# A change to a kernel

A Trainium2 kernel in raw Bass. Each change is traced through the code before it is run; then its result is given, and at the end why.

## The inputs

From the reference program:

~~~python
kernel_name = 'mk_gnn_preln_d4_gnn_r16_4f8170'
~~~

The reference program's inputs, by name, type and shape:

~~~text
x: float32 [625, 512]
src: int32 [20000]
dst: int32 [20000]
edge_attr_4: float32 [20000, 4]
edge_attr_64: float32 [20000, 64]
edge_attr_8: float32 [20000, 8]
edge_type_8: int32 [20000]
edge_weight: float32 [20000]
L0_gnn_W: float32 [512, 1024]
L0_gnn_b: float32 [512]
L1_gnn_basis0: float32 [4, 512, 512]
L1_gnn_comp0: float32 [8, 4]
L1_gnn_bias0: float32 [512]
L1_gnn_loop0: float32 [512, 512]
L1_gnn_basis1: float32 [4, 512, 512]
L1_gnn_comp1: float32 [8, 4]
L1_gnn_bias1: float32 [512]
L1_gnn_loop1: float32 [512, 512]
L2_gnn_W_up0: float32 [128, 128]
L2_gnn_W_up1: float32 [128, 128]
L2_gnn_W_mlp1: float32 [8, 64]
L2_gnn_W_mlp2: float32 [64, 64]
L2_gnn_W_mlp3: float32 [64, 64]
L2_gnn_W_mlp4: float32 [64, 512]
L2_gnn_W_out0: float32 [256, 128]
L2_gnn_W_out1: float32 [256, 128]
L3_gnn_W1: float32 [1088, 512]
L3_gnn_b1: float32 [512]
L3_gnn_W2: float32 [512, 512]
L3_gnn_b2: float32 [512]
L3_gnn_W3: float32 [1024, 512]
L3_gnn_b3: float32 [512]
L3_gnn_W4: float32 [512, 512]
L3_gnn_b4: float32 [512]
L3_gnn_gamma: float32 [512]
L3_gnn_beta: float32 [512]
~~~

## The kernel

This version passes the check below. Parts that the changes do not touch are left out, as marked.

~~~python
import numpy as np
import concourse.bass as bass
from concourse import mybir
from contextlib import ExitStack
FP32 = mybir.dt.float32
BF16 = mybir.dt.bfloat16
FP16 = mybir.dt.float16
I32 = mybir.dt.int32
U32 = mybir.dt.uint32
ALU = mybir.AluOpType
ACT = mybir.ActivationFunctionType
AX = mybir.AxisListType
P = 128
NODES, D, EDGES = 625, 512, 20000
NB, BN = 5, 125
EP = 125
EC = EDGES // EP
TG = 4
SG = TG * P
TH = TG // 2
HG = TH * P
RING = 4
NH = (EDGES + NB * (HG - 1)) // HG
NG = -(-NH // 2)
NH = 2 * NG
NT = NG * TG
RECORD = 80
A64, A8, SMALL, SRC, DST = 0, 64, 72, 77, 78
Y, WEIGHT = 0, 4
RELS, BASES = 8, 4
MUL, HID = 128, 64
CELL = 16
BUCKETS = NB * (P // CELL)
PAIR = 2 * P
NI = (EDGES + NB * (PAIR - 1)) // PAIR + NB * (P // CELL - 1)
NI += (2 - NI) % 4
# ... lines 37 to 44 stand in the diff
NAMED = 0x3F80
SILU_2MOM = 1.679177
EPS = 1e-5
LIMIT = 20.0
LOG_SCALE = 0.75 * 2.0 ** -64
# ... lines 50 to 55 left out
    def sb(self, name, shape, dt=FP32, ctx=None):
        return (ctx or self.keep).enter_context(self.nc.sbuf_tensor(name, shape, dt))
def constants(pg):
    nc = pg.nc
    pg.iota_free = pg.sb("iota_free", [P, P])
    pg.iota_src = pg.sb("iota_src", [P, PW], FP16)
    pg.iota_lane = pg.sb("iota_lane", [P, PT], BF16)
    pg.iota16 = pg.sb("iota16", [P, P], BF16)
    pg.lane_no = pg.sb("lane_no", [P, 1])
    pg.ident = pg.sb("ident", [P, P])
    pg.ones = pg.sb("ones", [P, P])
    pg.ident16 = pg.sb("ident16", [P, P], BF16)
    pg.before = pg.sb("before", [P, P])
    pg.ones16 = pg.sb("ones16", [P, 1], BF16)
    pg.ln2 = pg.sb("ln2", [P, 1])
    pg.log_bias = pg.sb("log_bias", [P, 1])
    pg.share_bias = pg.sb("share_bias", [P, 1])
    pg.record = pg.sb("slot_record", [P, NT, 4])
    pg.src_row = pg.sb("src_row", [P, NT], U32)
    pg.dst_in_block = pg.sb("dst_in_block", [P, NT])
    pg.block_of_tile = pg.sb("block_of_tile", [P, NT])
    pg.block_of_half = pg.sb("block_of_half", [1, NH], I32)
    pg.slot_row = pg.sb("slot_row", [EP, EC], U32)
    pg.x = pg.sb("x", [BN, NB, D])
    pg.x_stats = pg.sb("x_stats", [BN, NB, 6])
    pg.h_room = pg.sb("h", [P, NB, D])
    pg.h = pg.h_room[0:BN, :, :]
    pg.hT = pg.sb("hT", [P, D // P, NODES])
    pg.iota_twice = pg.hT[:, :, :].rearrange("p f n -> p (f n)")[:, PT:2 * PT].bitcast(BF16)\
        .rearrange("p (t j) -> p t j", j=2)
    pg.sorted = nc.dram_tensor("sorted_records", [NT * P, RECORD], FP32).ap()
    pg.pair_keep, pg.pair_once = ExitStack(), ExitStack()
    pg.pairs = pg.sb("pairs", [P, NB, COEFS + 1, PW], ctx=pg.pair_keep)
    pg.edge_record = pg.sb("edge_record", [P, LANDED, RECORD], ctx=pg.pair_keep)
    pg.last_ends = pg.sb("last_ends", [EP, EARLY - FIRST, 2], ctx=pg.pair_keep)
    pg.pair_src = pg.sb("pair_src", [P, PT], ctx=pg.pair_once)
    pg.pair_cell = pg.sb("pair_cell", [P, PT, CELL], BF16, pg.pair_once)
    pg.pair_high = pg.sb("pair_high", [P, PT, COEFS + 1], BF16, pg.pair_once)
    pg.pair_rest = pg.sb("pair_rest", [P, PT, COEFS], FP16, pg.pair_once)
    pg.pair_lane = pg.sb("pair_lane", [EP, EC], BF16, pg.pair_once)
    pg.pair_tile = pg.sb("pair_tile", [EP, EC], BF16, pg.pair_once)
    pg.key_part = pg.sb("key_part", [EP, 2, EC], FP16, pg.pair_once)
    pg.weight_part = pg.sb("weight_part", [EP, 3, EC], ctx=pg.pair_once)
    pg.weight_16 = pg.sb("edge_weight_16", [EP, 2, EC], BF16, pg.pair_once)
    pg.late_ends = pg.sb("late_ends", [EP, FIRST, 2], ctx=pg.pair_once)
    pg.column_of_item = pg.sb("column_of_item", [1, NI], I32, pg.pair_once)
    room = pg.pairs[:, :, :, :].rearrange("p s n d -> p (s n d)")
    late, rank, empty = (EC - EARLY) * RECORD, EC * BUCKETS, NT * RECORD // 5
    pg.late_record = room[0:EP, 0:late].rearrange("p (j r) -> p j r", r=RECORD)
    pg.bucket_rank = room[0:EP, late:late + rank].rearrange("p (b j) -> p b j", j=EC)
    pg.blank = room[:, late + rank:late + rank + empty]
    halves = room[0:EP, late + rank + empty:late + rank + empty + rank].bitcast(BF16)
    pg.first_in_row = halves[:, 0:rank].rearrange("p (b j) -> p b j", j=EC)
    pg.bucket_mine = halves[:, rank:2 * rank].rearrange("p (b j) -> p b j", j=EC)
    used = late + rank + empty + rank
    pg.bucket_slot = room[0:EP, used:used + rank].rearrange("p (b j) -> p b j", b=BUCKETS)
    pg.emptied = pg.keep.enter_context(nc.semaphore("emptied"))
    pg.x_in = pg.keep.enter_context(nc.semaphore("x_in"))
    pg.record_in = pg.keep.enter_context(nc.semaphore("late_record_in"))
    pg.scattered = pg.keep.enter_context(nc.semaphore("record_scattered"))
    pg.late_scattered = pg.keep.enter_context(nc.semaphore("late_record_scattered"))
    pg.arrived = [pg.keep.enter_context(nc.semaphore(f"arrived{b}")) for b in range(RING * TG)]
    pg.landed = [0] * (RING * TG)
    with nc.semaphore("filled") as filled, nc.Block() as block:
        @block.gpsimd
        def _(pool):
            nc.gpsimd.iota(pg.iota_free[:, :], [[1, P]], base=0, channel_multiplier=0,
# ... lines 123 to 144 left out
def place_edges(pg):
    nc = pg.nc
    with ExitStack() as ctx:
# ... lines 148 to 165 left out
        halves = pg.sb("halves", [P, NB], ctx=ctx)
# ... lines 167 to 181 left out
        row_ps = ctx.enter_context(nc.psum_tensor("row_ps", [P, 512], FP32))
        table_ps = ctx.enter_context(nc.psum_tensor("table_ps", [P, 512], FP32))
        sem = {n: ctx.enter_context(nc.semaphore(n)) for n in
# ... lines 185 to 188 left out
        def over_buckets(x, buckets):
            return x.rearrange("p (a j) -> p a j", a=1).broadcast_to([EP, buckets, EC])
        def over_j(x):
            return x.rearrange("p (b a) -> p b a", a=1).broadcast_to([EP, x.shape[1], EC])
        @block.sync
        def _(sp):
# ... lines 195 to 197 left out
            sp.dma_start(pg.edge_record[0:EP, 0:EARLY, :], records[:, 0:EARLY, :]).then_inc(sem["record_in"], 16)
            sp.dma_start(late[:, :, :], records[:, EARLY:EC, :]).then_inc(sem["record_in"], 16)
# ... lines 200 to 232 left out
        def _(act):
# ... lines 234 to 243 left out
            nc.scalar.copy(rel[:, :], ints[:, 2, :]).then_inc(sem["ints_read"], 1)
            act.wait_ge(sem["record_in"], 32)
            nc.scalar.copy(weight[:, 0:EARLY], pg.edge_record[0:EP, 0:EARLY, SMALL + WEIGHT])
            nc.scalar.copy(weight[:, EARLY:EC], late[:, :, SMALL + WEIGHT]).then_inc(sem["weight_read"], 1)
            act.wait_ge(sem["weight_read"], 1)
            for n in range(2):
# ... lines 250 to 252 left out
                nc.scalar.copy(weight_16[:, n, :], rest[:, :]).then_inc(sem["weight_rounded"], 1)
                act.wait_ge(sem["weight_rounded"], n + 1)
                nc.scalar.copy(pg.weight_part[:, n, :], weight_16[:, n, :]).then_inc(sem["weight_part"], 1)
# ... lines 256 to 269 left out
        def _(dve):
# ... lines 271 to 319 left out
            nc.vector.tensor_tensor(half_past[:, :, :],
                                    half_no[:, :].rearrange("p (a h) -> p a h", a=1).broadcast_to([P, NB - 1, NH]),
                                    last_half[:, 0:NB - 1].rearrange("p (b a) -> p b a", a=1)
                                    .broadcast_to([P, NB - 1, NH]), ALU.is_ge).then_inc(sem["half_compared"], 1)
# ... lines 324 to 343 left out
            nc.vector.tensor_reduce(bucket_of[:, :], reached[:, :], AX.X, ALU.add).then_inc(sem["tables_made"], 1)
# ... lines 345 to 374 left out
def order_pairs(pg):
    nc = pg.nc
    names_ps = pg.pair_once.enter_context(nc.psum_tensor("pair_names_ps", [P, 512], FP32))
    pg.names = names_ps[:, :].bitcast(BF16)[:, 0:PW]
    x_mv = pg.sb("x_mv", [BN, NB, 2], ctx=pg.pair_once)
    x_sd = pg.sb("x_sd", [BN, NB], ctx=pg.pair_once)
    pg.x_rs = pg.sb("x_rs", [BN, NB], ctx=pg.pair_once)
    pg.x_nmr = pg.sb("x_nmr", [BN, NB], ctx=pg.pair_once)
    with ExitStack() as ctx:
# ... lines 384 to 388 left out
        HOTS = pairs.shape[1] - (3 * P + PT) * BATCH
# ... lines 390 to 396 left out
        room = pg.h_room[:, :, :].rearrange("p b d -> p (b d)")
# ... lines 398 to 406 left out
        pg.minus_src = room_T[:, PT * COEFS:PT * (COEFS + 1)]
# ... lines 408 to 417 left out
        lanes_hot, keys_hot, weights_hot, rests_hot, free, zeroed, placed, comp_in, chain = (
            ctx.enter_context(nc.semaphore(n)) for n in (
                "pair_lanes_hot", "pair_keys_hot", "pair_weights_hot", "pair_rests_hot", "pair_hot_free", "pair_zeroed", "pair_placed",
                "pair_comp_in", "pair_chain"))
        names_made, masks_made, terms_made, terms_read, coefs_made, high_early, high_late = (
            ctx.enter_context(nc.semaphore(f"pair_{n}")) for n in (
# ... lines 424 to 428 left out
        x_chain, x_var, x_root = (ctx.enter_context(nc.semaphore(f"x_{n}")) for n in ("chain", "var", "root"))
# ... lines 430 to 481 left out
        def _(act):
# ... lines 483 to 499 left out
            for k, r in enumerate(RELS_IN_ORDER):
# ... lines 501 to 508 left out
                if k == RELS - 3:
                    act.wait_ge(coefs_made, 1)
                    nc.scalar.copy(pg.pair_high[:, :, 0:2], early_coefs(0)).then_inc(high_early, 1)
            act.wait_ge(x_var, 1)
            nc.scalar.sqrt(x_sd[:, :], x_sd[:, :]).then_inc(x_root, 1)
            for m in range(2):
                act.wait_ge(terms_read, 2 * (RELS - 1) + m + 1)
                nc.scalar.copy(pg.pair_high[:, :, BASES + 2 * m:BASES + 2 * m + 2], later_coefs(m)).then_inc(high_late, 1)
            act.wait_ge(coefs_made, 2)
            nc.scalar.copy(pg.pair_high[:, :, 2:4], early_coefs(1)).then_inc(high_early, 1)
        @block.vector
        def _(dve):
# ... lines 521 to 527 left out
            def numbers(size):
# ... lines 529 to 552 left out
            nc.vector.tensor_copy(named[:, :, :], named_i[:, :].bitcast(FP32).rearrange("p (b a) -> p b a", a=1)
                                  .broadcast_to([P, NB, P])).then_inc(names_made, 1)
# ... lines 555 to 622 left out
def scatter_records(pg, columns):
    for j in columns:
        pg.nc.gpsimd.indirect_dma_start(
            out=pg.sorted, out_offset=bass.IndirectOffsetOnAxis(ap=pg.slot_row[:, j:j + 1], axis=0),
            in_=pg.edge_record[0:EP, j % EARLY, :], in_offset=None).then_inc(
                pg.scattered if j < EARLY else pg.late_scattered, 16)
# ... lines 629 to 636 left out
def build_pairs(pg):
    nc = pg.nc
    ROUND, DVE_TURN = 4, 3
    with ExitStack() as ctx:
# ... lines 641 to 646 left out
        first_hot, off_made, second_hot, cells_made, used, added = (
            ctx.enter_context(nc.semaphore(f"pairs_{n}"))
# ... lines 649 to 651 left out
        def _(sp):
            sp.wait_ge(pg.scattered, 16 * FIRST)
            late_records(pg, sp, 0, FIRST)
        @block.tensor
        def _(pe):
            pe.sem_inc(used, 2)
            def products(g, h, turn, second):
                pe.wait_ge(cells_made, g + 1)
                pe.wait_ge(added, g + 1)
                for k in range(2):
# ... lines 662 to 665 left out
                    for sb in range(NB):
                        hot = src_hot[:, h, k, sb * P:(sb + 1) * P]
# ... lines 668 to 694 left out
        def _(act):
            act.sem_inc(second_hot, 1)
            def operand(g, h, second):
                act.wait_ge(second_hot, second)
                nc.scalar.activation(src_off[:, :], pg.iota_src[:, :], ACT.Abs,
                                     bias=pg.minus_src[:, bass.ds(2 * g + 1, 1)]).then_inc(off_made, 1)
# ... lines 701 to 722 left out
            def add(g, h):
                at = nc.vector.value_load(pg.column_of_item[0:1, bass.ds(g, 1)], min_val=0,
                                          max_val=(BUCKETS - 1) * CELL)
                dve.wait_ge(used, g + 3)
                dve.wait_ge(added, g + 2)
                into = pg.pairs[:, :, :, bass.ds(at, CELL)]
                nc.vector.tensor_tensor(into, into, ps[h][:, 0:NB, 0:(COEFS + 1) * CELL]
                                        .rearrange("p s (n d) -> p s n d", d=CELL), ALU.add).then_inc(added, 1)
# ... lines 731 to 740 left out
def gather_sems(pg, ctx, tag, ring=2):
    nc = pg.nc
    sems = {n: ctx.enter_context(nc.semaphore(f"{tag}_{n}")) for n in ("idx_copied", "gather_free", "passed")}
    sems["arrived"] = pg.arrived
    sems["before"] = list(pg.landed)
# ... lines 746 to 748 left out
def normalize(pg, tag, columns=None, sp_work=None, pool_work=None, pe_work=None, halves=False, room=None, stats=None):
    nc = pg.nc
    with ExitStack() as ctx:
        given = stats is not None
        if not given:
            stats = pg.sb(f"{tag}_stats", [BN, NB, 6], ctx=ctx)
# ... lines 755 to 759 left out
        chain, var, root, scaled, normed, turned, high_made, taken = (
            ctx.enter_context(nc.semaphore(f"{tag}_{n}"))
# ... lines 762 to 764 left out
        def _(dve):
# ... lines 766 to 782 left out
            if not halves:
                for b in range(NB):
                    dve.wait_ge(turned, b + 1)
# ... lines 786 to 794 left out
        def _(act):
# ... lines 796 to 803 left out
            if halves:
                for b in range(NB):
                    act.wait_ge(turned, b + 1)
                    nc.scalar.copy(hT_parts(pg)[:, 0, :, nodes_of(b)], ps[b % 2][:, :, 0:BN]).then_inc(high_made, 1)
# ... lines 808 to 819 left out
        def _(pe):
            if pe_work is not None:
                pe_work(pe)
            for b in range(NB):
# ... lines 824 to 829 left out
                last.then_inc(turned, 1)
# ... lines 831 to 843 left out
UT = 2 * TG
class ConvLoad:
    def __init__(self, pg, ctx):
        self.full = pg.sb("conv_w", [P, 4, D], ctx=ctx)
        self.w_in, self.w_split = (ctx.enter_context(pg.nc.semaphore(f"conv_{n}")) for n in ("w_in", "w_split"))
class ConvRoom:
    def __init__(self, pg, ctx, load):
# ... lines 851 to 856 left out
        self.w_high, self.w_read, self.bias_in = (
            ctx.enter_context(nc.semaphore(f"conv_{n}")) for n in ("w_high", "w_read", "bias_in"))
# ... lines 859 to 864 left out
def conv_weight_high(pg, room, act, m):
# ... lines 866 to 868 left out
    pg.nc.scalar.copy(room.parts[:, m % 2, 0, :, :], room.full[:, :, :]).then_inc(room.w_high, 1)
# ... lines 870 to 883 left out
def layer0(pg, conv, stats):
    nc = pg.nc
    with ExitStack() as ctx:
# ... lines 887 to 892 left out
        count_ps = ctx.enter_context(nc.psum_tensor("count_ps", [P, D], FP32))
        bias_in, counted, made, scaled, turned, high, low, out_made, added, biased, split, chain = (
            ctx.enter_context(nc.semaphore(f"first_{n}")) for n in (
                "bias_in", "counted", "made", "scaled", "turned", "high", "low", "out_made", "added", "biased",
                "split", "chain"))
        w_in, counts_early, counts_late, h_low, high_turned, h_turned, h_high, h_taken = (
            ctx.enter_context(nc.semaphore(f"first_{n}")) for n in (
                "w_in", "counts_early", "counts_late", "h_low", "high_turned", "h_turned", "h_high", "h_taken"))
        w_rest_in = ctx.enter_context(nc.semaphore("first_w_rest_in"))
# ... lines 902 to 905 left out
        mean_ps = [ctx.enter_context(nc.psum_tensor(f"mean_ps{n}", [P, D], FP32)) for n in range(2)]
        turn_ps = [ctx.enter_context(nc.psum_tensor(f"mean_turn{n}", [P, 4, P], FP32)) for n in range(2)]
        out_ps = [ctx.enter_context(nc.psum_tensor(f"first_out{n}", [P, D], FP32)) for n in range(2)]
# ... lines 909 to 922 left out
        def _(pe):
# ... lines 924 to 974 left out
            for b in range(NB):
# ... lines 976 to 985 left out
                last.then_inc(turned, 1)
                product(b)
        @block.scalar
        def _(act):
            for b in range(NB):
                act.wait_ge(high_turned, b + 1)
                nc.scalar.copy(hT[:, 0, :, nodes_of(b)], high_ps[b % 2][:, :, 0:BN]).then_inc(h_high, 1)
            for b in range(NB):
                act.wait_ge(turned, b + 1)
                if b >= 1:
                    act.wait_ge(out_made, b)
                nc.scalar.copy(totalT[:, 0, :, :], turn_ps[b % 2][:, :, 0:BN]).then_inc(high, 1)
        @block.gpsimd
        def _(pool):
# ... lines 1000 to 1009 stand in the diff
            def link(ins):
                done[0] += 1
                ins.then_inc(chain, 1)
                dve.wait_ge(chain, done[0])
# ... lines 1014 to 1017 left out
            def scale(b):
                dve.wait_ge(made, b + 1)
                if b >= 1:
                    dve.wait_ge(turned, b)
# ... lines 1022 to 1027 left out
            def add(b):
                dve.wait_ge(out_made, b + 1)
                dve.wait_ge(biased, b + 1)
                nc.vector.tensor_tensor(pg.x[:, b, :], pg.x[:, b, :], out_ps[b % 2][0:BN, :], ALU.add).then_inc(added, 1)
                dve.wait_ge(added, b + 1)
                nc.vector.bn_stats(out=stats[:, b, :], in_=pg.x[:, b, :])
# ... lines 1034 to 1057 left out
def relation_conv(pg, c, room, stats):
    nc = pg.nc
    UNITS = NT // UT
# ... lines 1061 to 1063 left out
    SETS = -(-NT // 16)
    FIRST_WEIGHT = c * (BASES + 1)
    with ExitStack() as ctx:
        mixed, bias, hT = room.mixed, room.bias[:, c, :], hT_parts(pg)
        out_ps = [ctx.enter_context(nc.psum_tensor(f"rc{c}_out{b}", [P, D], FP32)) for b in range(NB)]
        mix_ps = [ctx.enter_context(nc.psum_tensor(f"rc{c}_mix{n}", [P, D], FP32)) for n in range(2)]
        ends_named = ctx.enter_context(nc.semaphore(f"rc{c}_ends_named"))
        mix_made, mix_high, mix_taken, mix_read, out_made, chain, h_made, turned_h, h_high, h_taken = (
            ctx.enter_context(nc.semaphore(f"rc{c}_{n}")) for n in
            ("mix_made", "mix_high", "mix_taken", "mix_read", "out_made", "chain", "h_made", "turned_h", "h_high",
             "h_taken"))
        if c == 1:
# ... lines 1076 to 1078 left out
            place = pg.sb("place", [P, NT], ctx=ctx)
            filled = pg.sb("filled_slot", [P, NT], ctx=ctx)
# ... lines 1081 to 1083 left out
            halves = h_room[:, size:size + UT * P].bitcast(BF16)
            parts = halves[:, 0:UT * P].rearrange("p (t n a) -> p t n a", t=UT, n=2)
            turned = halves[:, UT * P:2 * UT * P]
            small_turned = room.spare[:, :, 0:D].rearrange("p n (s e) -> p n s e", e=P)
            attr_ps = ctx.enter_context(nc.psum_tensor("attr_ps", [P, 4, P], FP32))
            halves_ps = attr_ps[:, :, :].rearrange("p f e -> p (f e)").bitcast(BF16)
            high_made, low_made, turned_made, turned_taken, stored, chunk_read, small_made, small_taken, small_stored = (
                ctx.enter_context(nc.semaphore(f"attr_{n}")) for n in (
                    "high_made", "low_made", "turned_made", "turned_taken", "stored", "chunk_read", "small_made", "small_taken",
                    "small_stored"))
            landed = [ctx.enter_context(nc.semaphore(f"attr_landed{n}")) for n in range(2)]
# ... lines 1095 to 1103 left out
        def _(sp):
# ... lines 1105 to 1111 left out
            if c == 0:
                for m in range(1, BASES + 2):
                    load_conv_weight(pg, room, sp, m)
                    if m == 2:
                        sp.wait_ge(pg.scattered, 16 * EARLY)
                        late_records(pg, sp, FIRST, EARLY)
            else:
                load_conv_weight(pg, room, sp, FIRST_WEIGHT + 1)
                sp.wait_ge(pg.late_scattered, 16 * (EC - EARLY))
# ... lines 1121 to 1123 left out
                for u in range(UNITS):
                    sp.wait_ge(turned_taken, u + 1)
                    sp.dma_start(pg.attr_parts[2 * u:2 * u + 2, :, :].rearrange("g r e -> r g e"),
                                 turned[:, :].rearrange("p (g e) -> p g e", g=2)).then_inc(stored, 16)
# ... lines 1128 to 1132 left out
                    sp.wait_ge(small_taken, n + 1)
                    sp.dma_start(pg.attr8T.rearrange("(s t) a e -> (t a) s e", t=16)[:, sets, :],
                                 small_turned[:, n, 0:sets.stop - sets.start, :]).then_inc(small_stored, 16)
                sp.wait_ge(stored, 16 * UNITS)
                sp.wait_ge(small_stored, 16 * len(rounds()))
# ... lines 1138 to 1144 stand in the diff
                scatter_records(pg, range(EARLY + FIRST, EC))
        @block.tensor
        def _(pe):
            def weight_products(m, nodes):
                w = room.parts[:, m % 2, :, :, :]
# ... lines 1150 to 1216 left out
        def _(act):
            def take(u):
# ... lines 1219 to 1221 left out
                nc.scalar.copy(turned[:, :], halves_ps[:, :]).then_inc(turned_taken, 1)
            conv_weight_high(pg, room, act, FIRST_WEIGHT + 1)
            for n in range(STEPS):
# ... lines 1225 to 1230 left out
                nc.scalar.copy(mixed[0:BN, n % NB, 0, :], mix_ps[n % 2][0:BN, :]).then_inc(mix_high, 1)
                if n % NB == 2 and FIRST_WEIGHT + n // NB + 2 < CONVS * (BASES + 1):
                    conv_weight_high(pg, room, act, FIRST_WEIGHT + n // NB + 2)
                if c == 0 and n == NB:
                    act.wait_ge(pg.record_in, 32)
                    name_ends(pg, FIRST, pg.last_ends).then_inc(ends_named, 1)
            if c == 0:
                for b in range(NB):
                    act.wait_ge(turned_h, b + 1)
                    nc.scalar.copy(hT[:, 0, :, nodes_of(b)],
                                   mix_ps[b % 2][:, :].rearrange("p (f n) -> p f n", f=4)[:, :, 0:BN])\
                        .then_inc(h_high, 1)
            else:
# ... lines 1244 to 1246 left out
                for n, sets in enumerate(rounds()):
                    act.wait_ge(small_made, n + 1)
                    nc.scalar.copy(small_turned[:, n, 0:sets.stop - sets.start, :], attr_ps[:, 0:sets.stop - sets.start, :])\
                        .then_inc(small_taken, 1)
        @block.vector
        def _(dve):
# ... lines 1253 to 1263 left out
            def unit(u):
# ... lines 1265 to 1275 left out
                if (u + 1) * UT == at.stop:
                    nc.vector.tensor_copy(pg.record[:, at, :], tiles[:, :, SMALL:SMALL + 4])
# ... lines 1278 to 1301 left out
            def finish(b):
# ... lines 1303 to 1306 left out
                else:
                    link(nc.vector.tensor_tensor(pg.x[:, b, :], pg.x[:, b, :], out_ps[b][0:BN, :], ALU.add))
                    link(nc.vector.tensor_tensor(pg.x[:, b, :], pg.x[:, b, :], bias, ALU.add))
                    nc.vector.bn_stats(out=stats[:, b, :], in_=pg.x[:, b, :])
# ... lines 1311 to 1318 left out
                    transposed_low(b - 1)
            if c == 0:
                transposed_low(NB - 1)
def layers_0_and_1(pg):
    with ExitStack() as ctx:
# ... lines 1324 to 1330 stand in the diff
def group_by_group(eng, body):
    for g in range(NG):
        body(g, g % RING, g)
def message_pass(pg, tag, tableU, total, room, later):
    nc = pg.nc
    M = 8 * MUL
    LAST = NG - 1
    HALF = SG // 2
    with ExitStack() as ctx:
        got = pg.sb("u_got", [P, RING * TG, D], ctx=ctx)
        idx = pg.sb("u_idx", [P, RING, TG], U32, ctx)
        hot = pg.sb("u_hot", [P, 2 * TG, BN], ctx=ctx)
        w1, w2, w3, w4, loaded = room.w1, room.w2, room.w3, room.w4, room.loaded
        w4_parts = pg.sb("u_w4_parts", [P, 2, 2, D], BF16, ctx)
        attrT = pg.sb("u_attrT", [16, 2, HALF], ctx=ctx)
        hid = [pg.sb(f"u_hid{n}", [P, HALF], ctx=ctx) for n in range(2)]
        hid3 = pg.sb("u_hid3", [P, 2, HALF], ctx=ctx)
        hid3_low = pg.sb("u_hid3_low", [P, 2, HALF], BF16, ctx)
        t12 = pg.sb("u_t12", [P, 2, 2 * MUL], ctx=ctx)
        turned = pg.sb("u_turned", [P, TG, 3, MUL], ctx=ctx)
        q = pg.sb("u_q", [P, 2, TG, MUL], ctx=ctx)
        msg = pg.sb("u_msg", [P, TG, M], ctx=ctx)
        part = pg.sb("u_part", [BN, 2, M], ctx=ctx)
# ... lines 1354 to 1360 stand in the diff
                "parts_made", "cleared", "hot_ready", "scattered", "layer_made",
                "layer_done", "low_made", "tp_ready", "t12_ready", "turned_made", "q_made", "msg_dve", "msg_act", "summed", "added"))
        attr_in = [ctx.enter_context(nc.semaphore(f"u_attr_in{h}")) for h in range(2)]
        block = ctx.enter_context(nc.Block())
        def upper(x):
            return x.bitcast(BF16)[..., 1::2]
        @block.sync
        def _(sp):
            sp.sem_inc(layer_made, 6)
            def attributes(g, h):
                sp.wait_ge(layer_made, 3 * g + 1)
                for n in range(2):
                    sp.dma_start(attrT[8 * n:8 * n + 8, h, :].rearrange("r (k e) -> r k e", e=P),
                                 pg.attr8T[bass.ds(g * TG + 2 * n, 2), :, :].rearrange("k r e -> r k e"))\
# ... lines 1375 to 1387 left out
        def _(pool):
            free, arrived, earlier = sems["gather_free"], sems["arrived"], sems["before"]
            idx_copied, passed = sems["idx_copied"], sems["passed"]
            def gather_rows(g, r):
                pool.wait_ge(free, (g + 1) * TG)
                pool.sem_inc(passed, 1)
                nc.gpsimd.tensor_copy(idx[:, r, :], pg.src_row[:, bass.ds(g * TG, TG)]).then_inc(idx_copied, 1)
                pool.wait_ge(idx_copied, g + 1)
                pool.sem_inc(passed, 1)
            def gather(r, k):
                b = r * TG + k
                nc.gpsimd.indirect_dma_start(
                    out=got[:, b, :], out_offset=None, in_=tableU,
                    in_offset=bass.IndirectOffsetOnAxis(ap=idx[:, r, k:k + 1], axis=0)).then_inc(arrived[b], 16)
            def add(n):
                at = nc.gpsimd.value_load(pg.block_of_half[0:1, bass.ds(n, 1)], min_val=0, max_val=NB - 1)
                pool.wait_ge(summed, n + 1)
                if n >= 1:
                    pool.wait_ge(added, n)
                into = total[:, bass.ds(at, 1), :].rearrange("p a d -> p (a d)")
                nc.gpsimd.tensor_tensor(into, into, part[:, n % 2, :], ALU.add).then_inc(added, 1)
            def body(g, r, at):
                more = at + 2 < NG
                if more:
                    gather_rows(g + 2, (r + 2) % RING)
                for k in range(TG):
                    if more:
# ... lines 1415 to 1428 left out
        def _(pe):
            def layer(g, h, n):
# ... lines 1431 to 1435 left out
                nc.tensor.matmul(mlp_ps[:, 0:HALF], lhsT[:, :], rhs, start=True, stop=True).then_inc(layer_made, 1)
# ... lines 1437 to 1445 left out
            def scatter(g, h, k):
                t = g * TG + k
                if k % TH == 0 and g >= 1:
                    pe.wait_ge(summed, 2 * (g - 1) + k // TH + 1)
                if k == 0:
                    pe.wait_ge(hot_ready, g + 1)
                pe.wait_ge(msg_dve, t + 1 + TG)
                pe.wait_ge(msg_act, t + 1)
                nc.tensor.matmul(sum_ps[k // TH][0:BN, 0:D], hot[:, h * TG + k, :], msg[:, k, 0:D],
                                 start=(k % TH == 0), stop=(k % TH == TH - 1))
                nc.tensor.matmul(sum_ps[k // TH][0:BN, D:M], hot[:, h * TG + k, :], msg[:, k, D:M],
                                 start=(k % TH == 0), stop=(k % TH == TH - 1)).then_inc(scattered, 1)
            def body(g, r, at):
                h = r % 2
                for k in range(TG):
                    if k < TG - 1:
                        path_weights(g, h, k + 1)
                    elif at < LAST:
# ... lines 1464 to 1474 left out
        def _(act):
            def layer(g, h, n):
# ... lines 1477 to 1479 left out
                nc.scalar.activation(to, mlp_ps[:, 0:HALF], ACT.Silu, scale=float(scale)).then_inc(layer_done, 1)
            def vector_paths(g, h, k):
                t = g * TG + k
                act.wait_ge(t12_ready, t + 1)
                for m, at in enumerate((0, 2, 3, 4)):
                    of = slice(MUL, 2 * MUL) if m else slice(0, MUL)
                    last = nc.scalar.activation(msg[:, k, at * MUL:(at + 1) * MUL], t12[:, k % 2, of], ACT.Copy,
                                                scale=pg.record[:, bass.ds(t, 1), Y + m])
                last.then_inc(msg_act, 1)
            def take_sum(n):
                act.wait_ge(scattered, TH * (n + 1) + 2 * TG)
                if n >= 2:
                    act.wait_ge(added, n - 1)
                nc.scalar.copy(part[:, n % 2, :], sum_ps[n % 2][0:BN, :]).then_inc(summed, 1)
            def body(g, r, at):
                for k in range(TG):
                    vector_paths(g, r % 2, k)
                    if k < 3 and at < LAST:
                        layer(g + 1, 1 - r % 2, k)
                    if k == 0 and at > 0:
# ... lines 1500 to 1505 stand in the diff
            take_sum(NH - 1)
        @block.vector
        def _(dve):
            def hid3_low_part(g, h):
                dve.wait_ge(layer_done, 3 * g + 3)
                nc.vector.tensor_tensor(hid3_low[:, h, :], hid3[:, h, :], upper(hid3[:, h, :]),
                                        ALU.subtract).then_inc(low_made, 1)
            def hot_group(g, h):
# ... lines 1514 to 1517 stand in the diff
                    pg.dst_in_block[:, bass.ds(g * TG, TG)].rearrange("p (k a) -> p k a", a=1)
                    .broadcast_to([P, TG, BN]), ALU.is_equal).then_inc(hot_ready, 1)
            def turn(g, r, k):
                for b in (r * TG + k, r * TG + k + 1):
                    dve.wait_ge(sems["arrived"][b], sems["before"][b] + g // RING * 16 + 16)
# ... lines 1523 to 1537 stand in the diff
                b = r * TG + k
                tp = tp_ps[k % 2]
                s0 = got[:, b, 0:MUL].rearrange("p (a u) -> p a u", a=1).broadcast_to([P, 2, MUL])
                dve.wait_ge(scattered, t + TG + 1)
                dve.wait_ge(tp_ready, t + 1)
# ... lines 1543 to 1545 left out
                                        ALU.mult).then_inc(t12_ready, 1)
                if k == TG - 1 and more:
                    hid3_low_part(g + 1, 1 - r % 2)
                nc.vector.scalar_tensor_tensor(
                    out=msg[:, k, 5 * MUL:8 * MUL].rearrange("p (m u) -> p m u", m=3),
# ... lines 1551 to 1557 stand in the diff
                    dve.wait_ge(msg_dve, t + 1 + TG)
                    dve.sem_inc(sems["gather_free"], TG)
            def body(g, r, at):
                more = at < LAST
                for k in range(TG):
                    paths(g, r, k, more)
                    if k in (0, 2) and more:
                        turn(g + 1, (r + 1) % RING, k)
# ... lines 1566 to 1573 stand in the diff
            dve.wait_ge(loaded, 16 * 8)
            nc.vector.tensor_copy(w4_parts[:, :, 0, :], w4[:, :, :]).then_inc(parts_made, 1)
# ... lines 1576 to 1587 stand in the diff
    UNITS = 2 * NG
    AHEAD = 4
    bias2 = later.bias2
    got, sems, attr_in = gathers.got, gathers.sems, gathers.attr_in
    attrT, dst_all = gathers.attrT, gathers.dst_all
    with ExitStack() as ctx:
        hot = pg.sb("e_hot", [P, 2 * TG, P], BF16, ctx)
        hotT = pg.sb("e_hotT", [BN, 2, SG], BF16, ctx)
        off_lane = pg.sb("e_off_lane", [BN, 2, SG], BF16, ctx)
        offs_made = ctx.enter_context(nc.semaphore("e_offs_made"))
# ... lines 1598 to 1603 left out
        pre_ps = [ctx.enter_context(nc.psum_tensor(f"e_pre_ps{n}", [P, 2, SG], FP32)) for n in range(2)]
        two_ps = ctx.enter_context(nc.psum_tensor("e_two_ps", [P, 2, D], FP32))
        sum_ps = [ctx.enter_context(nc.psum_tensor(f"e_sum_ps{n}", [P, D], FP32)) for n in range(2)]
        (hot_ready, scattered, hotT_ready, pre_ready, grown1, widened1, logged1, den1_ready,
         mish1_ready, low1, two_ready, two_biased, grown2, widened2, logged2, den2_ready, mish2_ready,
         low2, added) = (
            ctx.enter_context(nc.semaphore(f"e_{n}")) for n in (
                "hot_ready", "scattered", "hotT_ready", "pre_ready", "grown1", "widened1",
# ... lines 1612 to 1669 left out
        def _(pe):
            def first_layer(n, g, r, u):
                h = r % 2
                blocks = [nc.tensor.value_load(pg.block_of_half[0:1, bass.ds(2 * g + half, 1)], min_val=0,
# ... lines 1674 to 1681 left out
                for i in range(2):
# ... lines 1683 to 1685 left out
                    for part in range(2):
                        for half, at in enumerate(blocks):
                            rows = by_dst[:, bass.ds(at, 1), part, cols].rearrange("p b d -> p (b d)")
# ... lines 1689 to 1709 left out
            def scatter(n, g, r, u):
# ... lines 1711 to 1713 left out
                for i in range(2):
                    for part, half in enumerate((upper(act2[:, u, i, :]), msg_low[:, u, i, :])):
                        last = nc.tensor.matmul(sum_ps[u][:, :], hot[:, (r % 2) * TG + 2 * u + i, :],
                                                half, start=(i == 0 and part == 0), stop=(i == 1 and part == 1))
                last.then_inc(scattered, 1)
# ... lines 1719 to 1732 left out
        def _(act):
# ... lines 1734 to 1737 left out
            def grow2(n, u):
                act.wait_ge(two_biased, 2 * n + 2 + 2)
                act.wait_ge(scattered, n - 1 + 2)
# ... lines 1741 to 1757 left out
            def body(n, g, r, u, at):
                more = ahead_of(at)
# ... lines 1760 to 1762 left out
                if more:
                    grow1(n + AHEAD, u)
                log2(n, u)
                if more:
# ... lines 1767 to 1789 left out
        def _(dve):
            def hot_rows(g, h):
                dve.wait_ge(scattered, 2 * g - 2 + 2)
                nc.vector.tensor_tensor(
                    hot[:, h * TG:(h + 1) * TG, :],
                    pg.iota16[:, :].rearrange("p (a n) -> p a n", a=1).broadcast_to([P, TG, P]),
                    pg.dst_in_block[:, bass.ds(g * TG, TG)].rearrange("p (k a) -> p k a", a=1)
                    .broadcast_to([P, TG, P]), ALU.is_equal).then_inc(hot_ready, 1)
# ... lines 1798 to 1821 left out
            def add(n, u):
                at = nc.vector.value_load(pg.block_of_half[0:1, bass.ds(n, 1)], min_val=0, max_val=NB - 1)
                dve.wait_ge(scattered, n + 1 + 2)
                dve.wait_ge(added, n + 2)
                into = total[:, bass.ds(at, 1), :].rearrange("p a d -> p (a d)")
                nc.vector.tensor_tensor(into, into, sum_ps[u][0:BN, :], ALU.add).then_inc(added, 1)
            def body(n, g, r, u, at):
# ... lines 1829 to 1842 stand in the diff
                if not last:
                    bias(n + 1, 1 - u, 1)
                final2(n, u)
            dve.sem_inc(added, 2)
            dve.sem_inc(mish1_ready, 2)
# ... lines 1848 to 1851 left out
            dve.sem_inc(scattered, 2)
# ... lines 1853 to 1864 left out
class MessageWeights:
    def __init__(self, pg, ctx):
# ... lines 1867 to 1871 left out
        self.zeroed, self.loaded, self.table_stored = (
            ctx.enter_context(nc.semaphore(f"u_{n}")) for n in ("zeroed", "loaded", "table_stored"))
# ... lines 1874 to 1885 left out
class LaterWeights:
    def __init__(self, pg, ctx):
# ... lines 1888 to 1894 left out
        self.edge_in, self.tail_in, self.table_stored = (
            ctx.enter_context(nc.semaphore(f"later_{n}")) for n in ("edge_in", "tail_in", "table_stored"))
# ... lines 1897 to 1914 left out
def up_rows(pg, room, table):
    nc = pg.nc
    with ExitStack() as ctx:
        w_up = pg.sb("w_up", [P, 2, MUL], ctx=ctx)
        rows = pg.sb("up_rows", [BN, NB, D], ctx=ctx)
        ps = [ctx.enter_context(nc.psum_tensor(f"up_ps{n}", [P, D], FP32)) for n in range(2)]
        w_in, made, taken = (ctx.enter_context(nc.semaphore(f"up_{n}")) for n in ("w_in", "made", "taken"))
# ... lines 1922 to 1929 left out
        normalize(pg, "n2", stats=pg.x_stats, columns=irreps, sp_work=load, pool_work=lambda pool: room.clear(pg, pool))
# ... lines 1931 to 1952 left out
def out_rows(pg, later, total):
    nc = pg.nc
    scale = SILU_2MOM / np.sqrt(float(HID)) / np.sqrt(float(MUL)) / np.sqrt(2.0 * MUL) / 10.0
    with ExitStack() as ctx:
        totalT = pg.sb("total2T", [P, 2, 8, BN], ctx=ctx)
        turn_ps = [[ctx.enter_context(nc.psum_tensor(f"out_turn{n}{i}", [P, 4, P], FP32)) for i in range(2)]
                   for n in range(2)]
        out_ps = [ctx.enter_context(nc.psum_tensor(f"out_ps{n}", [P, D], FP32)) for n in range(2)]
        inner_ps = [ctx.enter_context(nc.psum_tensor(f"inner_ps{n}", [P, D], FP32)) for n in range(2)]
        turned, first_taken, second_taken, made, read, chain = (
            ctx.enter_context(nc.semaphore(f"out_{n}"))
            for n in ("turned", "first_taken", "second_taken", "made", "read", "chain"))
        block = ctx.enter_context(nc.Block())
        @block.tensor
        def _(pe):
            def turn(b):
# ... lines 1969 to 1974 left out
                last.then_inc(turned, 1)
# ... lines 1976 to 1991 left out
        def _(act):
            for b in range(NB):
                act.wait_ge(turned, b + 1)
                if b >= 2:
                    act.wait_ge(made, b - 1)
                nc.scalar.copy(totalT[:, b % 2, 0:4, :], turn_ps[b % 2][0][:, :, 0:BN]).then_inc(first_taken, 1)
        @block.vector
        def _(dve):
# ... lines 2000 to 2004 left out
            def take(b):
                dve.wait_ge(turned, b + 1)
# ... lines 2007 to 2035 left out
class EdgeGathers:
    def __init__(self, pg, ctx):
# ... lines 2038 to 2043 left out
        self.attr_in = [ctx.enter_context(pg.nc.semaphore(f"e_attr_in{h}")) for h in range(2)]
# ... lines 2045 to 2061 left out
def edge_tables(pg, later, table, by_dst, w_attr, w_attr_rest, w2, gathers, total):
    nc = pg.nc
    pg.dst_row = nc.dram_tensor("dst_row", [NG, SG], BF16).ap()
    with ExitStack() as ctx:
# ... lines 2066 to 2071 left out
        dst_made, dst_taken, src_made, src_high, src_taken, to_made, to_taken, to_high, w_high, stored, table_stored, cleared = (
            ctx.enter_context(nc.semaphore(f"tables_{n}"))
# ... lines 2074 to 2093 left out
        def _(act):
            nc.scalar.copy(w_attr[:, :], later.attr[:, :]).then_inc(w_high, 1)
            for b in range(NB):
                if b < 4:
                    nc.scalar.copy(w2[:, 0, b, :], later.big[:, 2, b, :]).then_inc(w_high, 1)
                act.wait_ge(src_made, b + 1)
                nc.scalar.copy(rows[:, b, 0, :], src_ps[b % 2][0:BN, :]).then_inc(src_high, 1)
            for b in range(NB):
                act.wait_ge(to_taken, b + 1)
                nc.scalar.copy(by_dst[:, b, 0, :], x_dst[:, b, :]).then_inc(to_high, 1)
# ... lines 2104 to 2159 left out
def node_tail(pg, later, total):
    nc = pg.nc
    with ExitStack() as ctx:
# ... lines 2163 to 2166 left out
        stats = pg.sb("f_stats", [BN, NB, 6], ctx=ctx)
# ... lines 2168 to 2175 left out
        (turned, taken, made, clamped, grown, mish_chain, shared, mished, u_turned, u_taken, out_made, summed,
         h_ready, x_ready, var, root, scaled, normed, chain, final, stored) = (
            ctx.enter_context(nc.semaphore(f"tail_{n}")) for n in (
# ... lines 2179 to 2185 left out
        def _(pe):
            def turn(b):
# ... lines 2188 to 2192 left out
                last.then_inc(turned, 1)
# ... lines 2194 to 2233 left out
        def _(act):
            def take(b):
                act.wait_ge(turned, b + 1)
                if b >= 2:
                    act.wait_ge(made, b - 1)
                nc.scalar.copy(totalT[:, b % 2, :, :], turn_ps[b % 2][:, :, 0:BN]).then_inc(taken, 1)
# ... lines 2240 to 2263 left out
        def _(dve):
# ... lines 2265 to 2292 left out
            def factors(n, blocks):
# ... lines 2294 to 2347 left out
    pg = Program(nc, args, out)
# ... lines 2349 to 2370 left out
~~~

## The check

Each version is built for the chip and then run in the instruction-level simulator with its race detector on. The run must end, and the outputs must be finite and agree with the reference within bounds. A version can fail by a data race, a semaphore race, a deadlock, NaN or inf, wrong values, a read of memory that it has not written, or a refusal by the build. The simulator fills memory that was never written with NaN and refuses most reads of bytes that still belong to an earlier tile.

## Change 1, to the kernel above

~~~diff
--- before.py
+++ after.py
@@ -37,8 +37,8 @@
 PT = 2 * NI
 EARLY = EC // 2
 LANDED = EC // 2
-FIRST = 52
-BESIDE = 64
+FIRST = 54
+BESIDE = (58, 72)
 BATCH = 8
 PW = NB * P
 COEFS = 2 * BASES
@@ -1000,10 +1000,11 @@
             at = slice(EARLY_SETS, NB)
             nc.gpsimd.tensor_tensor(linked[1][:, at, :], pg.pairs[0:BN, at, COEFS, :], linked[0][:, at, :],
                                     ALU.subtract).then_inc(counts_late, 1)
+            scatter_records(pg, range(FIRST, BESIDE[0]))
             pool.wait_ge(bias_in, 16)
             for b in range(NB):
                 nc.gpsimd.tensor_tensor(pg.x[:, b, :], pg.x[:, b, :], bias[:, :], ALU.add).then_inc(biased, 1)
-            scatter_records(pg, range(FIRST, BESIDE))
+            scatter_records(pg, range(*BESIDE))
         @block.vector
         def _(dve):
             done = [0]
@@ -1138,7 +1139,6 @@
         @block.gpsimd
         def _(pool):
             if c == 0:
-                scatter_records(pg, range(BESIDE, EARLY))
                 pool.wait_ge(pg.record_in, 16)
                 scatter_records(pg, range(EARLY, EARLY + FIRST))
                 pool.wait_ge(ends_named, 1)
@@ -1324,7 +1324,8 @@
         conv = ConvLoad(pg, ctx)
         layer0(pg, conv, pg.x_stats)
         room = ConvRoom(pg, ctx, conv)
-        normalize(pg, "n1", halves=True, room=room, stats=pg.x_stats)
+        normalize(pg, "n1", halves=True, room=room, stats=pg.x_stats,
+                  pool_work=lambda pool: scatter_records(pg, range(BESIDE[1], EARLY)))
         for c in range(CONVS):
             relation_conv(pg, c, room, pg.x_stats)
     pg.pair_keep.close()
@@ -1339,7 +1340,8 @@
     with ExitStack() as ctx:
         got = pg.sb("u_got", [P, RING * TG, D], ctx=ctx)
         idx = pg.sb("u_idx", [P, RING, TG], U32, ctx)
-        hot = pg.sb("u_hot", [P, 2 * TG, BN], ctx=ctx)
+        HOTS = 3
+        hot = pg.sb("u_hot", [P, HOTS * TG, BN], ctx=ctx)
         w1, w2, w3, w4, loaded = room.w1, room.w2, room.w3, room.w4, room.loaded
         w4_parts = pg.sb("u_w4_parts", [P, 2, 2, D], BF16, ctx)
         attrT = pg.sb("u_attrT", [16, 2, HALF], ctx=ctx)
@@ -1354,7 +1356,10 @@
         mlp_ps = ctx.enter_context(nc.psum_tensor("u_mlp_ps", [P, SG], FP32))
         tp_ps = [ctx.enter_context(nc.psum_tensor(f"u_tp_ps{n}", [P, D], FP32)) for n in range(2)]
         sum_ps = [ctx.enter_context(nc.psum_tensor(f"u_sum_ps{n}", [P, M], FP32)) for n in range(2)]
+        factor_ps = ctx.enter_context(nc.psum_tensor("u_factor_ps", [P, 512], FP32))
+        factors = factor_ps[:, 0:3 * NT].rearrange("p (t m) -> p t m", m=3)
         sems = gather_sems(pg, ctx, "u", RING)
+        held = ctx.enter_context(nc.semaphore("u_held"))
         (parts_made, cleared, hot_ready, scattered, layer_made, layer_done, low_made,
          tp_ready, t12_ready, turned_made, q_made, msg_dve, msg_act, summed, added) = (
             ctx.enter_context(nc.semaphore(f"u_{n}")) for n in (
@@ -1451,9 +1456,9 @@
                     pe.wait_ge(hot_ready, g + 1)
                 pe.wait_ge(msg_dve, t + 1 + TG)
                 pe.wait_ge(msg_act, t + 1)
-                nc.tensor.matmul(sum_ps[k // TH][0:BN, 0:D], hot[:, h * TG + k, :], msg[:, k, 0:D],
+                nc.tensor.matmul(sum_ps[k // TH][0:BN, 0:D], hot[:, g % HOTS * TG + k, :], msg[:, k, 0:D],
                                  start=(k % TH == 0), stop=(k % TH == TH - 1))
-                nc.tensor.matmul(sum_ps[k // TH][0:BN, D:M], hot[:, h * TG + k, :], msg[:, k, D:M],
+                nc.tensor.matmul(sum_ps[k // TH][0:BN, D:M], hot[:, g % HOTS * TG + k, :], msg[:, k, D:M],
                                  start=(k % TH == 0), stop=(k % TH == TH - 1)).then_inc(scattered, 1)
             def body(g, r, at):
                 h = r % 2
@@ -1500,6 +1505,7 @@
                         take_sum(2 * g - 1)
                     if k == 2:
                         take_sum(2 * g)
+            nc.scalar.copy(factors, pg.record[:, :, Y + 1:Y + 4]).then_inc(held, 1)
             for n in range(3):
                 layer(0, 0, n)
             group_by_group(act, body)
@@ -1510,8 +1516,10 @@
                 dve.wait_ge(layer_done, 3 * g + 3)
                 nc.vector.tensor_tensor(hid3_low[:, h, :], hid3[:, h, :], upper(hid3[:, h, :]),
                                         ALU.subtract).then_inc(low_made, 1)
-            def hot_group(g, h):
-                dve.wait_ge(scattered, g * TG + TG)
+            def hot_group(g):
+                h = g % HOTS
+                if g >= HOTS:
+                    dve.wait_ge(scattered, (g - HOTS + 1) * TG + 2 * TG)
                 nc.vector.tensor_tensor(
                     hot[:, h * TG:(h + 1) * TG, :],
                     pg.iota_free[:, 0:BN].rearrange("p (a n) -> p a n", a=1).broadcast_to([P, TG, BN]),
@@ -1523,15 +1531,11 @@
                 nc.vector.tensor_tensor(
                     turned[:, k:k + 2, :, :],
                     got[:, r * TG + k:r * TG + k + 2, MUL:D].rearrange("p k (m u) -> p k m u", m=3),
-                    pg.record[:, bass.ds(g * TG + k, 2), Y + 1:Y + 4].rearrange("p k (m a) -> p k m a", a=1)
+                    factors[:, g * TG + k:g * TG + k + 2, :].rearrange("p k (m a) -> p k m a", a=1)
                     .broadcast_to([P, 2, 3, MUL]), ALU.mult).then_inc(turned_made, 1)
-            def inner_first(g, h):
+            def inner(g, h):
                 dve.wait_ge(turned_made, 2 * g + 2)
-                nc.vector.tensor_tensor(q[:, h, :, :], turned[:, :, 0, :], turned[:, :, 1, :],
-                                        ALU.add).then_inc(q_made, 1)
-            def inner_second(g, h):
-                dve.wait_ge(q_made, 2 * g + 1)
-                nc.vector.tensor_tensor(q[:, h, :, :], q[:, h, :, :], turned[:, :, 2, :],
+                nc.vector.tensor_reduce(q[:, h, :, :], turned[:, :, :, :].rearrange("p k m u -> p k u m"), AX.X,
                                         ALU.add).then_inc(q_made, 1)
             def paths(g, r, k, more):
                 t = g * TG + k
@@ -1551,7 +1555,7 @@
                     in0=tp[:, 2 * MUL:3 * MUL].rearrange("p (a u) -> p a u", a=1).broadcast_to([P, 3, MUL]),
                     scalar=pg.record[:, bass.ds(t, 1), Y], in1=got[:, b, MUL:D].rearrange("p (m u) -> p m u", m=3),
                     op0=ALU.mult, op1=ALU.mult)
-                dve.wait_ge(q_made, 2 * g + 2)
+                dve.wait_ge(q_made, g + 1)
                 nc.vector.tensor_tensor(msg[:, k, MUL:2 * MUL], tp[:, 3 * MUL:4 * MUL], q[:, r % 2, k, :],
                                         ALU.mult).then_inc(msg_dve, 1)
                 if k == TG - 1:
@@ -1561,13 +1565,12 @@
                 more = at < LAST
                 for k in range(TG):
                     paths(g, r, k, more)
+                    if k == 0 and more:
+                        hot_group(g + 1)
                     if k in (0, 2) and more:
                         turn(g + 1, (r + 1) % RING, k)
-                    if k == 2 and more:
-                        hot_group(g + 1, 1 - r % 2)
                 if more:
-                    inner_first(g + 1, 1 - r % 2)
-                    inner_second(g + 1, 1 - r % 2)
+                    inner(g + 1, 1 - r % 2)
             dve.sem_inc(sems["gather_free"], RING * TG)
             dve.sem_inc(msg_dve, TG)
             dve.sem_inc(scattered, 2 * TG)
@@ -1576,12 +1579,12 @@
             dve.wait_ge(parts_made, 1)
             nc.vector.tensor_tensor(w4_parts[:, :, 1, :], w4[:, :, :], w4_parts[:, :, 0, :],
                                     ALU.subtract).then_inc(parts_made, 1)
-            hot_group(0, 0)
+            dve.wait_ge(held, 1)
+            hot_group(0)
             hid3_low_part(0, 0)
             for k in (0, 2):
                 turn(0, 0, k)
-            inner_first(0, 0)
-            inner_second(0, 0)
+            inner(0, 0)
             group_by_group(dve, body)
 def edge_mlp_pass(pg, table_src, by_dst, w_attr, w_attr_rest, w2, later, gathers, total):
     nc = pg.nc
@@ -1829,14 +1832,14 @@
                 more = ahead_of(at)
                 last = at == NG - 1 and u == 1
                 widen2(n, u)
+                if at >= 2 or (at == 1 and u == 1):
+                    add(n - 3, 1 - u)
                 if at + 2 < NG or (at + 2 == NG and u == 0):
                     final1(n + AHEAD - 1, g + 1 + u, r + 1 + u, 1 - u)
                 if more:
                     widen1(n + AHEAD, u)
                 if not last:
                     bias(n + 1, 1 - u, 0)
-                if at >= 2 or (at == 1 and u == 1):
-                    add(n - 3, 1 - u)
                 if u == 1:
                     if at + 1 < NG:
                         hot_rows(g + 1, (r + 1) % 2)
~~~

### Trace

Step 1. Hunks in order.
- Constants: `FIRST` 52 to 54; `BESIDE` becomes the pair (58, 72). Touches `last_ends`, `late_ends`, and the counts on `scattered`.
- `layer0` Pool: columns 54..57 are scattered before the `bias_in` wait and 58..71 after the bias adds.
- `relation_conv` Pool: the tail scatter is removed.
- `layers_0_and_1`: that tail, columns 72..79, becomes `pool_work` of `normalize`.
- `message_pass` storage: `hot` goes from 8 to 12 tiles; new PSUM tensor `factor_ps`, view `factors`, semaphore `held`.
- PE scatter: the hot index becomes `g % HOTS * TG + k`.
- ACT: one copy of record columns into `factors`.
- DVE: `hot_group` has a new wait and place; `turn` reads `factors`; two adds become one `tensor_reduce`; the `q_made` wait is `g + 1`.
- `edge_mlp_pass` DVE: `add(n - 3, 1 - u)` moves ahead of `final1`, `widen1` and the first `bias`.

Step 2. Sizes. EC = 20000/125 = 160, so EARLY = 80. NH = (20000 + 5·255)//256 = 83, NG = 42, NH = 84, NT = 168. `last_ends` has 26 columns and `late_ends` 54, a shift of 16 bytes per partition between them. 3·NT = 504, which fits the 512 fp32 of one bank.

Step 3. Is every early column scattered exactly once? The printed ranges are 54..57, 58..71 and 72..79. Together with the first 54, whose loop is in left-out lines, they make 80. `sp.wait_ge(pg.scattered, 16 * EARLY)` in c = 0 wants 1280 = 80·16, the full total, so no partial count of in-flight DMAs is relied on. In `build_pairs` the wait is 16·54 and the columns from 54 on are issued only in the later blocks of `layer0` and `normalize`, so no other column can fill that count, provided the unseen first loop uses `FIRST`.

Step 4. Can a scatter read a column that a late record is overwriting? `late_records(pg, sp, 0, FIRST)` refills columns 0..53, behind the wait for exactly those scatters. The Pool scatters in `layer0` and `normalize` read 54..79. The refill of 54..79 follows the 1280 wait. The late scatter `range(EARLY, EARLY + FIRST)` reads slots 0..53 after `record_in` 16, and the last one, 134..159, reads slots 54..79 after `ends_named`, which follows ACT's `record_in` 32. All ranges agree with the new `FIRST`. `edge_record` lives in `pair_keep`, closed after both convolutions, so the scatters of the `normalize` block read live memory.

Step 5. Does Pool in `layer0` stall anything? DVE's `add(b)` waits `biased`. The four scatters ahead of the bias adds carry no wait, so `biased` is only later. In `normalize` the `pool_work` call lies in left-out lines; the parameter already exists and `up_rows` passes one. Whether it runs when `halves` is true is not printed. If it were skipped, the 1280 wait would never be met; nothing printed suggests that.

Step 6. PSUM in `message_pass`: `mlp_ps` 512 fp32 is one bank, `tp_ps` two, `sum_ps` 2 × 1024 fp32 four, `factor_ps` one. The total is eight, and the Trainium skill's PSUM page gives 8 banks per partition. The listing from the SBUF tiles through `sems` is fully printed here, so no other bank is taken in this function; a bank held by a caller is not shown. SBUF growth is 4·125·4 = 2000 bytes per partition; the total cannot be formed from the printed lines.

Step 7. `factors`: who writes it before `turn` reads? ACT's first instruction shown copies `pg.record[:, :, Y + 1:Y + 4]`, that is columns 1..3 of four, as [P,168,3] fp32 to PSUM, a legal 4-byte write. `pg.record` was filled in the c = 1 block, an earlier block. DVE does `dve.wait_ge(held, 1)` before `turn(0, 0, 0)`. The last read is g = 41, k = 2, rows 166..167, written. `turn` has `got` in SBUF and `factors` in PSUM, and the PSUM page allows VectorE at most one tensor input from PSUM. After `held` nobody writes that bank and only DVE reads it, so no bank collision arises.

Step 8. Hot slots. `scattered` starts at 8, and group j finishes at 8 + 4(j+1). `hot_group(g)` for g ≥ 3 waits (g−2)·4 + 8 = 4g. At g = 3 that is 12, group 0 done, and slot 0 was group 0's. At g = 20 it is 80: group 17 done, 17 % 3 = 2 = 20 % 3. At g = 41 it is 164, group 38 done, both in slot 2. Groups 0, 1 and 2 take fresh slots. PE reads `g % HOTS * TG + k` = 0..11 after `hot_ready` g + 1. `hot_group(0)` to `hot_group(41)` each run once: body 41 has `more` false. Can the wait block early in body g? `hot_group(g + 1)` needs group g−2, while `paths(g, r, 0)` just before it waited scattered ≥ 4g + 5, beyond 4g + 4. It closes at once.

Step 9. `q` and `turned`. Is `turned` overwritten before the reduction has read it? `turn(g + 1)` at k = 0 follows `paths(g, r, 0)`, which waits `q_made` g + 1, reached only when `inner(g)` finishes. For g = 0 the value is 1, for g = 41 it is 42; one increment per group matches. `inner` waits `turned_made` 2g + 2, two turns per group. Its input `p k u m` is [128,4,128,3], reduced on the innermost axis into [128,4,128] of `q`; all fp32, three terms as before. Could `inner(g + 1)` overwrite `q` that `paths(g − 1)` still reads? The line `dve.wait_ge(msg_dve, t + 1 + TG)` at k = 3 of g − 1 counts all those products complete. No printed line elsewhere uses `q_made`.

Step 10. The moved `add`. It could deadlock if scatter n−3 on PE needs DVE work that now stands behind it, such as `final1(n + 3)` or `bias(n + 1)`. `add(n − 3)` waits scattered ≥ n (start 2, unit n−3 done gives n) and added ≥ n − 1, the n−3 earlier adds plus 2. In front of it stands `widen2(n, u)`, whose body is left out but which works on what `grow2(n)` made. `grow2(n)` waits `scattered` ≥ n + 1, stronger than the add's n. So when `widen2` passes, unit n−3 has been scattered and the add cannot block; nothing behind it is needed. First trip n = 3 waits 3, last n = 83 waits 83.

Step 11. Does the move change a PSUM order? It reads `sum_ps[1 - u]`, the parity of n − 3, and increments `added` sooner. The next writer of that bank is unit n − 1, whose wait is left out, but its count meaning is unchanged. The adds into `total` remain in order through `added`.

Step 12. Weighing. No fault was found in the printed lines. Residual risks are the unseen `pool_work` branch, the unseen first scatter loop and the SBUF total. The riskiest new access is DVE's read of `factors` in PSUM, closed by `dve.wait_ge(held, 1)`; next comes the moved `add`, closed by `act.wait_ge(scattered, n - 1 + 2)` ahead of `widen2`. The forecast is a pass.

Verdict before the run: it passes the check (chance of passing: 85 in 100).

### Result

The version passed the check. It also gave the right result on a Trainium2 chip.

## Why change 1 passed

A near version failed with a data race:

~~~text
PsumBankConflict: PSUM bank conflict (core 0): PE WRITE(u_mlp_ps) and the earlier DVE READ(u_mlp_ps) both use PSUM bank 0, partitions 0-31, and nothing orders them: the earlier instruction is DVE instruction #790 and engine PE is only synchronized with DVE instructions through #787.
Prior Instruction I-11128 : DVE TensorTensor wait:S[u_scattered]>=4 out=[dt.float32@u_hot_set:[[1000, 128], [1, 500]]] in=[dt.float32@u_mlp_ps_set+256:[[512, 128], [0, 4], [1, 125]], dt.float32@dst_in_block_set:[[168, 128], [1, 4], [0, 125]]] op=AluOpType.is_equal  update:S[u_hot_ready]++1
[cut]
~~~

From that version to this one (the hunks that bear on the fault; 3 others are left out):

~~~diff
--- before.py
+++ after.py
@@ -1358,5 +1359,4 @@
         factor_ps = ctx.enter_context(nc.psum_tensor("u_factor_ps", [P, 512], FP32))
         factors = factor_ps[:, 0:3 * NT].rearrange("p (t m) -> p t m", m=3)
-        numbers = mlp_ps[:, HALF:HALF + BN]
         sems = gather_sems(pg, ctx, "u", RING)
         held = ctx.enter_context(nc.semaphore("u_held"))
@@ -1507,5 +1507,4 @@
                         take_sum(2 * g)
             nc.scalar.copy(factors, pg.record[:, :, Y + 1:Y + 4]).then_inc(held, 1)
-            nc.scalar.copy(numbers, pg.iota_free[:, 0:BN]).then_inc(held, 1)
             for n in range(3):
                 layer(0, 0, n)
@@ -1518,9 +1517,11 @@
                 nc.vector.tensor_tensor(hid3_low[:, h, :], hid3[:, h, :], upper(hid3[:, h, :]),
                                         ALU.subtract).then_inc(low_made, 1)
-            def hot_group(g, h):
-                dve.wait_ge(scattered, g * TG + TG)
+            def hot_group(g):
+                h = g % HOTS
+                if g >= HOTS:
+                    dve.wait_ge(scattered, (g - HOTS + 1) * TG + 2 * TG)
                 nc.vector.tensor_tensor(
                     hot[:, h * TG:(h + 1) * TG, :],
-                    numbers.rearrange("p (a n) -> p a n", a=1).broadcast_to([P, TG, BN]),
+                    pg.iota_free[:, 0:BN].rearrange("p (a n) -> p a n", a=1).broadcast_to([P, TG, BN]),
                     pg.dst_in_block[:, bass.ds(g * TG, TG)].rearrange("p (k a) -> p k a", a=1)
                     .broadcast_to([P, TG, BN]), ALU.is_equal).then_inc(hot_ready, 1)
@@ -1579,6 +1580,6 @@
             nc.vector.tensor_tensor(w4_parts[:, :, 1, :], w4[:, :, :], w4_parts[:, :, 0, :],
                                     ALU.subtract).then_inc(parts_made, 1)
-            dve.wait_ge(held, 2)
-            hot_group(0, 0)
+            dve.wait_ge(held, 1)
+            hot_group(0)
             hid3_low_part(0, 0)
             for k in (0, 2):
~~~

The place most easily broken is VectorE reading copied constants out of PSUM while TensorE runs beside it. Here the only such bank is `factor_ps`: a [P, 512] fp32 tensor of its own, filled once by ScalarE, read after `dve.wait_ge(held, 1)`, and written by no printed matmul. `hot_group` takes its numbers from SBUF, `pg.iota_free[:, 0:BN]`.

The near version kept those numbers in `numbers = mlp_ps[:, HALF:HALF + BN]`, columns 256 to 380 of a one-bank tensor whose columns 0 to 255 `layer` writes with `nc.tensor.matmul(mlp_ps[:, 0:HALF], ...)`. The message names this: DVE instruction #790 reads `u_mlp_ps_set+256`, its `u_scattered` wait of 4 matches `hot_group(0, 0)`, and PE is synchronized with DVE only through #787. The exact PE matmul is not printed; a `layer` product is likely.

`held` orders ScalarE's copy before the read, but nothing holds PE back until the read ends. Disjoint columns do not help: the Trainium skill's PSUM page says two engines must be kept apart by bank and quadrant, not by address. That page reports error 1004 and wrong reads for such a collision; no chip run of the near version is shown. Removing `numbers`, with the SBUF read restored, is what prevents the race; the three-deep `hot` ring is a separate change.

The trace in hindsight. The forecast was right. Step 7 decided it: one writer of `factor_ps`, the `held` wait, and no other engine in that bank, with step 6 counting 1 + 2 + 4 + 1 = 8 banks. The hot-ring waits recount to 4g (12, 80, 164), and the moved `add` waits for n.

Step 3 rested on an unseen first scatter loop, step 5 on the unseen `pool_work` branch, step 10 on the left-out body of `widen2`, and step 11 on an unseen wait before the bank's next write. The pass settles, for this version, that all early columns are scattered, that SBUF has room, and that the moved `add` does not block.

To carry over. When a constant is moved into PSUM for VectorE to read, check every other engine's access to that bank and quadrant, including disjoint columns, and find the wait or barrier that orders each one; a bank to itself, filled once, as `factor_ps` is in its block, needs inside that block only the wait on its fill.
